# A change to a kernel

A Trainium2 kernel in Tile for eight cores. Each change is traced through the code before it is run; then its result is given, and at the end why.

## The inputs

From the reference program:

~~~python
kernel_name = 'mk_conv_seq_d2_conv_nchw64_a5f704'
~~~

The reference program's inputs, by name, type and shape, before any split over the cores:

~~~text
x: bfloat16 [8, 64, 64, 64]
L0_conv_wq: bfloat16 [64, 64]
L0_conv_bq: bfloat16 [64]
L0_conv_wk: bfloat16 [64, 64]
L0_conv_bk: bfloat16 [64]
L0_conv_wv: bfloat16 [64, 64]
L0_conv_bv: bfloat16 [64]
L1_conv_move1: bfloat16 [1, 64, 1, 1]
L1_conv_w1: bfloat16 [64, 64, 1, 1]
L1_conv_cb1: bfloat16 [64]
L1_conv_gamma1: bfloat16 [64]
L1_conv_beta1: bfloat16 [64]
L1_conv_rm1: bfloat16 [64]
L1_conv_rv1: bfloat16 [64]
L1_conv_move3: bfloat16 [1, 64, 1, 1]
L1_conv_w3: bfloat16 [64, 64, 3, 3]
L1_conv_cb3: bfloat16 [64]
L1_conv_gamma3: bfloat16 [64]
L1_conv_beta3: bfloat16 [64]
L1_conv_rm3: bfloat16 [64]
L1_conv_rv3: bfloat16 [64]
L1_conv_move5: bfloat16 [1, 64, 1, 1]
L1_conv_w5: bfloat16 [64, 64, 5, 5]
L1_conv_cb5: bfloat16 [64]
L1_conv_gamma5: bfloat16 [64]
L1_conv_beta5: bfloat16 [64]
L1_conv_rm5: bfloat16 [64]
L1_conv_rv5: bfloat16 [64]
L1_conv_gw: bfloat16 [64, 16]
L1_conv_gb: bfloat16 [64]
~~~

## The kernel

This version passes the check below.

~~~python
from concourse import mybir, bass, masks
from concourse.replica_groups import get_cc_xor_peer_info
F = mybir.ActivationFunctionType
A = mybir.AluOpType
AX = mybir.AxisListType
BF = mybir.dt.bfloat16
F32 = mybir.dt.float32
ET = mybir.EngineType
PADW = 68
BIG = 1e30
SEGS = [(0, 3, 3, 0)] + [(8 * g - 2, 8 * g + 2, 4, 256 * g - 64) for g in range(1, 7)] + [(54, 56, 2, 1728), (58, 61, 3, 1856)]
PIECES = [(0, 192, (0, 1)), (192, 256, (1, 2)), (448, 512, (2, 4)), (960, 768, (4, 7)), (1728, 320, (7, 9))]
QG = [(512 * i, 512) for i in range(7)] + [(3584, 256), (3840, 256)]
def input_shard_spec():
    return {"x": (("core_a", "core_b", "hbm"), None, None, None)}
def kernel(tc, ins, outs):
    nc = tc.nc
    with (
        tc.tile_pool(name="cst", bufs=1) as cst,
        tc.tile_pool(name="wk", bufs=2) as wk,
        tc.tile_pool(name="ex", bufs=8) as ex,
        tc.tile_pool(name="ps", bufs=3, space=bass.MemoryType.PSUM) as ps,
        tc.tile_pool(name="pa", bufs=1, space=bass.MemoryType.PSUM) as pa,
        tc.tile_pool(name="pm", bufs=1, space=bass.MemoryType.PSUM) as pm,
        tc.manual_schedule(engines={ET.PE, ET.Activation, ET.DVE}),
    ):
        def misc(name):
            return pm.tile([128, 512], F32, name=name, tag="misc")
        def psS():
            return ps.tile([128, 2, 512], F32, name="S", tag="S")
        mm = nc.tensor.matmul
        xr = ins["x"].rearrange("b c h w -> (b c) (h w)").rearrange("c (h t) -> h c t", h=2)
        X = cst.tile([128, 2048], BF, name="X")
        Wqk = cst.tile([64, 3, 64], BF, name="Wqk")
        nc.sync.dma_start(X[:, 0:1024], xr[:, :, 0:1024])
        nc.sync.dma_start(X[:, 1024:2048], xr[:, :, 1024:2048])
        nc.sync.dma_start(Wqk[:, 1, :], ins["L0_conv_wk"][:, :])
        nc.sync.dma_start(Wqk[:, 0, :], ins["L0_conv_wq"][:, :])
        idf = cst.tile([128, 128], F32, name="idf")
        masks.make_identity(nc, idf[:])
        nc.gpsimd.dma_start(Wqk[:, 2, :], ins["L0_conv_wv"][:, :])
        P = cst.tile([64, 32], BF, name="P")
        order = ["L0_conv_bq", "L0_conv_bv"]
        for n in ("cb", "gamma", "beta", "rm", "rv", "move"):
            order += [f"L1_conv_{n}{k}" for k in (1, 3, 5)]
        NT = {1: 1, 3: 9, 5: 25}
        WK = {k: cst.tile([64, 64, NT[k]], BF, name=f"WK{k}") for k in (1, 3, 5)}
        def ld_param(j):
            src = ins[order[j]]
            if len(src.shape) == 4:
                src = src.rearrange("a c h w -> (a h w c)")
            nc.sync.dma_start(P[:, j:j + 1], src[:, None])
        ld_param(0)
        for k in (5, 3, 1):
            nc.sync.dma_start(WK[k][:], ins[f"L1_conv_w{k}"].rearrange("o i a b -> o i (a b)"))
        for j in range(1, 20):
            ld_param(j)
        GD = cst.tile([64, 2, 64], BF, name="GD")
        nc.gpsimd.memset(GD[:], 0.0)
        for g in range(4):
            nc.sync.dma_start(P[g * 16:(g + 1) * 16, 20:21],
                              ins["L1_conv_gb"].rearrange("(j g) -> g j", g=4)[g, :, None])
        for g in range(4):
            for d in range(2):
                nc.sync.dma_start(GD[g * 16:(g + 1) * 16, d, g * 16:(g + 1) * 16], ins["L1_conv_gw"][g * 16:(g + 1) * 16, :])
        warm = cst.tile([128, 1], F32, name="warm")
        nc.vector.memset(warm[:], 0.0)
        nc.scalar.activation(warm[:], warm[:], F.Exp)
        wz = cst.tile([128, 512], BF, name="wz")
        nc.vector.memset(wz[:], 0.0)
        def warm_pe(n):
            mwz = psS()
            for _ in range(n):
                mm(mwz[:, 0, :], lhsT=wz[:, 0:128], rhs=wz[:], start=True, stop=True)
        warm_pe(8)
        AT = cst.tile([128, 2, 128], BF, name="AT")
        WV = cst.tile([128, 2, 64], BF, name="WV")
        g2 = cst.tile([128, 2], BF, name="g2")
        nc.vector.memset(AT[:], 0.0)
        nc.vector.memset(WV[:], 0.0)
        nc.vector.memset(g2[:], 0.0)
        id2 = cst.tile([128, 2, 128], BF, name="id2")
        nc.gpsimd.memset(id2[:], 0.0)
        idb = cst.tile([64, 64], BF, name="idb")
        idh = cst.tile([128, 128], BF, name="idh")
        onesr = cst.tile([1, 128], F32, name="onesr")
        nc.vector.memset(onesr[:], 1.0)
        V = cst.tile([128, 32, 65], BF, name="V")
        nc.gpsimd.memset(V[:, :, 64:65], 1.0)
        xs = cst.tile([128, 2], F32, name="xs")
        xm = cst.tile([128, 1], F32, name="xm")
        def xsum(q):
            xj = wk.tile([128, 1024], BF, name="xj")
            nc.vector.tensor_scalar(xj[:], X[:, q * 1024:(q + 1) * 1024], -1.0 / 4096.0, None, op0=A.mult, op1=A.add, accum_out=xs[:, q:q + 1])
        xsum(0)
        nc.vector.tensor_copy(idb[:], idf[0:64, 0:64])
        xsum(1)
        nc.vector.tensor_tensor(xm[:], xs[:, 0:1], xs[:, 1:2], op=A.add)
        mv = psS()
        for h in range(2):
            mm(mv[h * 64:h * 64 + 64, 0, 0:64], lhsT=Wqk[:, 2, :], rhs=idb[:], start=True, stop=True)
        mA = misc("mA")
        for h in range(2):
            mm(mA[h * 64:h * 64 + 64, 0:128], lhsT=Wqk[:, 0, :], rhs=Wqk[:, 1, :].unsqueeze(1).to_broadcast([64, 2, 64]), start=True, stop=True)
        AMf = cst.tile([128, 128], F32, name="AMf")
        nc.scalar.activation(AMf[:], mA[:, 0:128], F.Copy, scale=0.125)
        for h in range(2):
            nc.vector.tensor_scalar(AT[h * 64:h * 64 + 64, h, :], mA[h * 64:h * 64 + 64, 0:128], 0.125, None, op0=A.mult)
        for h in range(2):
            nc.vector.tensor_copy(WV[h * 64:h * 64 + 64, h, :], mv[h * 64:h * 64 + 64, 0, 0:64])
        warm_pe(2)
        tp0 = psS()
        mc = psS()
        mm(mc[:, 0, 0:1], lhsT=AMf[:], rhs=xm[:], start=True, stop=True)
        mm(tp0[:, 0, :], lhsT=AT[:, 0, :], rhs=X[:, 0:512], start=True, stop=True)
        c0 = cst.tile([128, 1], F32, name="c0")
        nc.vector.tensor_copy(c0[:], mc[:, 0, 0:1])
        T = cst.tile([128, 4096], BF, name="T")
        nc.scalar.activation(T[:, 0:512], tp0[:, 0, :], F.Identity, bias=c0[:])
        nc.vector.tensor_copy(idh[:], idf[:])
        warm_pe(2)
        def t_proj(i, n=2):
            tp = psS()
            for u in range(n):
                mm(tp[:, u, :], lhsT=AT[:, (i + u) // 4, :], rhs=X[:, ((i + u) % 4) * 512:((i + u) % 4) * 512 + 512], start=True, stop=True)
            nc.vector.tensor_scalar(T[:, i * 512:(i + n) * 512], tp[:, 0:n, :].rearrange("p u t -> p (u t)"), c0[:], None, op0=A.add)
        def v_proj(r):
            vp = psS()
            for b in range(8):
                j = r * 8 + b
                mm(vp[:, b // 4, (b % 4) * 128:(b % 4 + 1) * 128], lhsT=X[:, j * 128:(j + 1) * 128], rhs=WV[:].rearrange("p h c -> p (h c)"),
                   start=(b % 4 == 0), stop=(b % 4 == 3), skip_group_check=True)
            nc.vector.tensor_copy(V[:].rearrange("p (h j) c -> p j h c", h=2)[:, r * 8:r * 8 + 8, :, 0:64],
                                  vp[:].rearrange("p a (b h c) -> p (a b) h c", b=4, h=2))
        QD = cst.tile([128, 8], F32, name="QD")
        MV = cst.tile([128, 2], F32, name="MV")
        MB = cst.tile([128, 2], F32, name="MB")
        inv = cst.tile([64, 3], F32, name="inv")
        Q = cst.tile([64, 8], F32, name="Q")
        Pf = cst.tile([64, 21], F32, name="Pf")
        GW = cst.tile([128, 2, 4, 16], F32, name="GW")
        yc = cst.tile([128, 1], F32, name="yc")
        idf2 = cst.tile([64, 2, 64], F32, name="idf2")
        def pv(i):
            return Pf[:, 2 + 3 * i:5 + 3 * i]
        def params():
            for d in range(2):
                for h in range(2):
                    nc.gpsimd.tensor_copy(id2[h * 64:h * 64 + 64, h, d * 64:d * 64 + 64], idf[h * 64:h * 64 + 64, h * 64:h * 64 + 64])
                nc.gpsimd.tensor_copy(idf2[:, d, :], idf[0:64, 0:64])
            nc.gpsimd.tensor_copy(Pf[:], P[:, 0:21])
            hm = cst.tile([64, 3], F32, name="hm")
            nc.gpsimd.memset(hm[:], -0.5)
            t3 = cst.tile([64, 3], F32, name="t3")
            nc.gpsimd.tensor_scalar(t3[:], pv(4), 1e-5, None, op0=A.add)
            nc.gpsimd.tensor_tensor(inv[:], t3[:], hm[:], op=A.pow)
            nc.gpsimd.tensor_tensor(inv[:], inv[:], pv(1), op=A.mult)
            b3 = cst.tile([64, 3], F32, name="b3")
            nc.gpsimd.tensor_tensor(b3[:], pv(0), pv(3), op=A.subtract)
            nc.gpsimd.tensor_tensor(b3[:], b3[:], inv[:], op=A.mult)
            nc.gpsimd.tensor_tensor(b3[:], b3[:], pv(2), op=A.add)
            b1 = cst.tile([64, 1], F32, name="b1")
            nc.gpsimd.tensor_tensor(b1[:], b3[:, 0:1], b3[:, 1:2], op=A.add)
            nc.gpsimd.tensor_tensor(b1[:], b1[:], b3[:, 2:3], op=A.add)
            nc.gpsimd.tensor_scalar(Q[:, 0:1], b1[:], 0.5, None, op0=A.mult)
            nc.gpsimd.tensor_copy(Q[:, 1:4], pv(5))
            nc.gpsimd.tensor_scalar(Q[:, 4:5], Pf[:, 1:2], 2.0, None, op0=A.mult)
            nc.gpsimd.tensor_scalar(Q[:, 5:6], Pf[:, 20:21], 0.5, None, op0=A.mult)
        def params2():
            mq = misc("mq")
            mm(mq[:, 0:6], lhsT=idf2[:], rhs=Q[:, 0:6], start=True, stop=True)
            nc.vector.tensor_copy(QD[:, 0:6], mq[:, 0:6])
            nc.vector.tensor_copy(MV[0:64, 0:1], QD[0:64, 3:4])
            nc.vector.tensor_copy(MV[64:128, 0:1], QD[64:128, 2:3])
            nc.vector.tensor_copy(MV[0:64, 1:2], QD[0:64, 1:2])
            nc.vector.tensor_copy(MV[64:128, 1:2], QD[64:128, 3:4])
        def gate_w():
            mg = misc("mg")
            mm(mg[:, 0:64], lhsT=GD[:], rhs=idb[:], start=True, stop=True)
            for d in range(2):
                nc.vector.tensor_copy(GW[:, d, :, :], mg[:, 0:64].rearrange("p (j g) -> p g j", g=4))
        un = {}
        def un_g():
            mkq = misc("mkq")
            for h in range(2):
                mm(mkq[h * 64:h * 64 + 64, 0:1], lhsT=Wqk[:, 1, :], rhs=P[:, 0:1], start=True, stop=True)
            for h in range(2):
                nc.vector.scalar_tensor_tensor(g2[h * 64:h * 64 + 64, h:h + 1], c0[h * 64:h * 64 + 64, :], -8.0, mkq[h * 64:h * 64 + 64, 0:1], op0=A.mult, op1=A.add)
        def un_z():
            mz = misc("mz")
            for j in range(16):
                mm(mz[:, 2 * j:2 * j + 2], lhsT=X[:, j * 128:(j + 1) * 128], rhs=g2[:], start=(j == 0), stop=(j == 15), skip_group_check=True)
            z = cst.tile([128, 32], F32, name="z")
            nc.vector.tensor_copy(z[:], mz[:, 0:32])
            zm = cst.tile([128, 1], F32, name="zm")
            nc.vector.reduce_max(zm[:], z[:], axis=AX.X)
            un["z"], un["zm"] = z, zm
        def un_m():
            mzt = misc("mzt")
            mm(mzt[0:1, 0:128], lhsT=un["zm"][:], rhs=idf[:], start=True, stop=True)
            nzm = cst.tile([1, 1], F32, name="nzm")
            nc.vector.tensor_reduce(nzm[:], mzt[0:1, 0:128], axis=AX.X, op=A.max, negate=True)
            un["nzm"] = nzm
        def un_b():
            mzb = misc("mzb")
            mm(mzb[:, 0:1], lhsT=onesr[:], rhs=un["nzm"][:], start=True, stop=True)
            nzb = cst.tile([128, 1], F32, name="nzb")
            nc.vector.tensor_copy(nzb[:], mzb[:, 0:1])
            un["nzb"] = nzb
        def un_e():
            ez = cst.tile([128, 32], BF, name="ez")
            nc.scalar.activation(ez[:], un["z"][:], F.Exp, bias=un["nzb"][:])
            un["ez"] = ez
        def un_v():
            mu = misc("mu")
            for b in range(32):
                j, h = divmod(b, 2)
                mm(mu[0:1, 0:65], lhsT=un["ez"][:, b:b + 1], rhs=V[:, h * 16 + j, :], start=(b == 0), stop=(b == 31))
            ur = cst.tile([1, 2, 64], F32, name="ur")
            for d in range(2):
                nc.vector.tensor_copy(ur[:, d, :], mu[0:1, 0:64])
            us = cst.tile([1, 1], F32, name="us")
            nc.vector.reciprocal(us[:], mu[0:1, 64:65])
            un["ur"], un["us"] = ur, us
        def un_y():
            mub = misc("mub")
            mm(mub[:, 0:1], lhsT=un["ur"][:], rhs=un["us"][:], start=True, stop=True)
            nc.vector.tensor_tensor(yc[:], mub[:, 0:1], QD[:, 4:5], op=A.add)
            nc.vector.tensor_scalar(MB[:], MV[:], yc[:], None, op0=A.add)
        taps = []
        for dy in range(3):
            for dx in range(3):
                taps.append((0, dy, dx, (5, dy * 5 + dx), (3, dy * 3 + dx)))
        for dy, dx in [(0, 3), (1, 3), (2, 3), (3, 0), (3, 2), (4, 0), (4, 2)]:
            taps.append((1, dy, dx, (5, dy * 5 + dx), (5, dy * 5 + dx + 1)))
        taps.append((2, 2, 2, (1, 0), (5, 24)))
        taps.append((1, 3, 4, (5, 19), None))
        sc = cst.tile([64, 3], F32, name="sc")
        nmean = cst.tile([64, 3], F32, name="nmean")
        WS = cst.tile([64, 18, 2, 64], BF, name="WS")
        WC = cst.tile([128, 18, 64], BF, name="WC")
        SG = {}
        def w_abs(ki, k):
            nc.vector.tensor_reduce(sc[:, ki:ki + 1], WK[k][:].rearrange("o i t -> o (i t)"), axis=AX.X, op=A.add, apply_absolute_value=True)
        def w_mean(ki, k):
            SG[k] = cst.tile([64, 64, NT[k]], BF, name=f"SG{k}")
            nc.vector.tensor_scalar(SG[k][:].rearrange("o i t -> o (i t)"), WK[k][:].rearrange("o i t -> o (i t)"), -1.0 / (64 * NT[k]), None,
                                    op0=A.mult, op1=A.add, accum_out=nmean[:, ki:ki + 1])
        def w_sign(ki, k):
            zz = cst.tile([64, 64 * NT[k]], BF, name=f"Zw{k}")
            nc.vector.tensor_scalar(zz[:], WK[k][:].rearrange("o i t -> o (i t)"), nmean[:, ki:ki + 1], BIG, op0=A.add, op1=A.mult)
            nc.vector.tensor_scalar(SG[k][:].rearrange("o i t -> o (i t)"), zz[:], 1.0, -1.0, op0=A.min, op1=A.max)
        def w_scale():
            for ki, k in enumerate((1, 3, 5)):
                sgf = SG[k][:].rearrange("o i t -> o (i t)")
                nc.vector.scalar_tensor_tensor(sc[:, ki:ki + 1], sc[:, ki:ki + 1], 0.5 / (64 * NT[k]), inv[:, ki:ki + 1], op0=A.mult, op1=A.mult)
                nc.vector.tensor_scalar(sgf, sgf, sc[:, ki:ki + 1], None, op0=A.mult)
        def w_asm(lo, hi, eng):
            for s in range(lo, hi):
                for d, t in enumerate(taps[s][3:]):
                    if t is not None:
                        eng.tensor_copy(WS[:, s, d, :], SG[t[0]][:, :, t[1]])
                    else:
                        eng.memset(WS[:, s, d, :], 0.0)
        def w_prep(s0, n):
            mw = psS()[:].rearrange("p a c -> p (a c)")
            for s in range(n):
                mm(mw[:, s * 64:(s + 1) * 64], lhsT=WS[:, s0 + s, :, :], rhs=idb[:], start=(s % 8 == 0), stop=(s % 8 == 7 or s == n - 1), skip_group_check=True)
            nc.vector.tensor_copy(WC[:, s0:s0 + n, :], mw[:, 0:n * 64].rearrange("p (s c) -> p s c", s=n))
        B = []
        offs = [((2, 2), (1, 1)), ((2, 2), (2, 1)), ((2, 2), (0, 0))]
        for q in range(3):
            t = cst.tile([128, PADW, PADW], BF, name=f"B{q}")
            nc.gpsimd.memset(t[:], 0.0)
            B.append(t)
        Yc = cst.tile([128, 2048], F32, name="Yc")
        SC = cst.tile([128, 2048], F32, name="SC")
        acc = cst.tile([128, 9], F32, name="acc")
        def norm(qi, av, direct=False):
            q0, qn = QG[qi]
            nb = qn // 128
            O = av[:, 0:nb * 65].rearrange("p (b c) -> p b c", b=nb)
            if not direct:
                Os = wk.tile([128, 4, 65], F32, name="O")
                nc.vector.tensor_copy(Os[:, 0:nb, :], O)
                O = Os[:, 0:nb, :]
            rc = wk.tile([128, 4], F32, name="rc")
            nc.vector.reciprocal(rc[:, 0:nb], O[:, :, 64])
            On = wk.tile([128, 4, 64], F32, name="On")
            nc.vector.tensor_tensor(On[:, 0:nb, :], O[:, :, 0:64], rc[:, 0:nb].unsqueeze(2).to_broadcast([128, nb, 64]), op=A.mult)
            H = wk.tile([128, 2, 4, 2, 64], BF, name="H")
            dup = On[:, 0:nb, :].unsqueeze(2).to_broadcast([128, nb, 2, 64])
            nc.vector.tensor_copy(H[:, 0, 0:nb, :, :], dup)
            nc.vector.tensor_tensor(H[:, 1, 0:nb, :, :], dup, H[:, 0, 0:nb, :, :], op=A.subtract)
            return H
        def y_init(qi, ys):
            q0, qn = QG[qi]
            h, t0 = divmod(q0, 2048)
            for t in ys:
                mm(t[:, 0:qn], lhsT=id2[:, h, :], rhs=X[:, t0:t0 + qn], start=True, stop=False, skip_group_check=True)
        def transp(qi, H, y0=None):
            q0, qn = QG[qi]
            nb = qn // 128
            ys = y0 or [misc("yp")]
            yp = ys[0]
            if y0 is None:
                y_init(qi, ys)
            for t in ys[::-1]:
                for b in range(nb):
                    for e in range(2):
                        mm(t[:, b * 128:(b + 1) * 128], lhsT=H[:, e, b, :, :], rhs=idh[:], start=False, stop=(b == nb - 1 and e == 1), skip_group_check=True)
            Yd = wk.tile([128, 512], F32, name="Yd")
            r0, nr = q0 // 64, qn // 64
            Z = wk.tile([128, 2, 512], BF, name="Z")
            def bmap(q, d):
                oy, ox = offs[q][d]
                return B[q][d * 64:d * 64 + 64, oy + r0:oy + r0 + nr, ox:ox + 64]
            def sgn(q, d, z):
                nc.vector.tensor_scalar(bmap(q, d), Z[d * 64:d * 64 + 64, z, 0:qn].rearrange("p (r c) -> p r c", c=64), 1.0, -1.0, op0=A.min, op1=A.max)
            def sgn_act(q, d, z):
                nc.scalar.activation(bmap(q, d), ys[1][d * 64:d * 64 + 64, 0:qn].rearrange("p (r c) -> p r c", c=64), F.Sign, bias=MB[d * 64:d * 64 + 64, z:z + 1])
            if y0:
                sgn_act(0, 1, 0)
                sgn_act(1, 1, 1)
                sgn_act(2, 1, 1)
                sgn_act(2, 0, 1)
                nc.vector.tensor_scalar(Z[:, 0, 0:qn], yp[:, 0:qn], MB[:, 0:1], BIG, op0=A.add, op1=A.mult)
                sgn(0, 0, 0)
                sgn(1, 0, 0)
                nc.vector.tensor_scalar(Yd[:, 0:qn], yp[:, 0:qn], yc[:], None, op0=A.add)
            else:
                nc.vector.tensor_scalar(Yd[:, 0:qn], yp[:, 0:qn], yc[:], None, op0=A.add)
                for q in range(2):
                    nc.vector.tensor_scalar(Z[:, q, 0:qn], Yd[:, 0:qn], MV[:, q:q + 1], BIG, op0=A.add, op1=A.mult)
                for q, d, z in ((0, 0, 0), (0, 1, 0), (1, 0, 0), (1, 1, 1), (2, 0, 1), (2, 1, 1)):
                    sgn(q, d, z)
            for (ra, rb, n, col) in SEGS:
                for d, rr in enumerate((ra, rb)):
                    lo, hi = max(r0, rr), min(r0 + nr, rr + n)
                    if lo < hi:
                        nc.gpsimd.tensor_copy(Yc[d * 64:d * 64 + 64, col + (lo - rr) * 64:col + (hi - rr) * 64],
                                              Yd[d * 64:d * 64 + 64, (lo - r0) * 64:(hi - r0) * 64])
        cvp = {}
        def conv(k, lo, hi):
            ra, rb, n, col = SEGS[k]
            w = n * 64
            if lo == 0:
                cvp[k] = misc("cv")
            for s in range(lo, hi):
                q, dy, dx, _, _ = taps[s]
                for d, rr in enumerate((ra, rb)):
                    mm(cvp[k][d * 64:d * 64 + 64, 0:w], lhsT=WC[:, s, :], rhs=B[q][:, rr + dy:rr + dy + n, dx:dx + 64],
                       start=(s == 0), stop=(s == 17), skip_group_check=True)
            if hi == 18:
                nc.vector.tensor_scalar(SC[:, col:col + w], cvp[k][:, 0:w], QD[:, 0:1], None, op0=A.add, op1=A.add, accum_out=acc[:, k:k + 1])
                nc.gpsimd.tensor_tensor(Yc[:, col:col + w], Yc[:, col:col + w], SC[:, col:col + w], op=A.add)
        tiles = []
        for qi, (q0, qn) in enumerate(QG):
            per = 512 // qn
            for jj in range(16 // per):
                tiles.append((qi, [jj * per + u for u in range(per)], jj == 0, jj == 16 // per - 1))
        avs, Es, Ons = {}, {}, {}
        def do_s(t):
            qi, js, _, _ = tiles[t]
            q0, qn = QG[qi]
            S = psS()
            for u, j in enumerate(js):
                for h in range(2):
                    mm(S[:, h, u * qn:(u + 1) * qn], lhsT=X[h * 64:h * 64 + 64, j * 128:(j + 1) * 128], rhs=T[h * 64:h * 64 + 64, q0:q0 + qn],
                       start=(u == 0), stop=(u == len(js) - 1), skip_group_check=True)
            E = ex.tile([128, 2, 512], BF, name="E", tag="E")
            nc.scalar.activation(E[:], S[:], F.Exp)
            Es[t] = E
        def do_av(t):
            qi, js, first, last = tiles[t]
            q0, qn = QG[qi]
            nb = qn // 128
            E = Es.pop(t)
            if first:
                avs[qi] = pa.tile([128, 512], F32, name="av", tag="av")
            for h in range(2):
                for u, j in enumerate(js):
                    for b in range(nb):
                        mm(avs[qi][:, b * 65:(b + 1) * 65], lhsT=E[:, h, u * qn + b * 128:u * qn + (b + 1) * 128], rhs=V[:, h * 16 + j, :],
                           start=(first and h == 0 and u == 0 and b == 0), stop=(last and h == 1 and u == len(js) - 1 and b == nb - 1), skip_group_check=True)
            if last:
                Ons[qi] = norm(qi, avs[qi], direct=(qi == 8))
        bg = {}
        def at(p, f, *a):
            bg.setdefault(p, []).append((f, a))
        at(2, un_g)
        at(3, t_proj, 1)
        at(4, un_z)
        at(4, w_abs, 2, 5)
        at(5, w_mean, 2, 5)
        at(6, un_m)
        at(6, w_sign, 2, 5)
        at(7, un_b)
        at(7, t_proj, 3)
        at(7, params)
        at(8, un_e)
        at(8, w_abs, 1, 3)
        at(8, w_mean, 1, 3)
        at(9, w_sign, 1, 3)
        at(9, w_abs, 0, 1)
        at(9, w_mean, 0, 1)
        at(9, w_sign, 0, 1)
        at(10, un_v)
        at(10, w_scale)
        at(10, w_asm, 9, 18, nc.gpsimd)
        at(11, params2)
        at(11, t_proj, 5)
        at(11, w_asm, 0, 9, nc.vector)
        at(12, un_y)
        at(14, w_prep, 0, 16)
        at(15, w_prep, 16, 2)
        at(15, gate_w)
        at(16, lambda: transp(0, Ons[0]))
        at(18, conv, 0, 0, 9)
        at(19, conv, 0, 9, 18)
        at(20, lambda: transp(1, Ons[1]))
        at(21, t_proj, 7, 1)
        for u in range(3):
            at(22 + 2 * u, conv, 1, 6 * u, 6 * u + 6)
        for g in range(2, 7):
            at(8 * g + (10 if g == 6 else 11), lambda g=g: transp(g, Ons[g]))
            for u in range(3):
                at(59.5 + u if g == 6 else 8 * g + 13 + 2 * u, conv, g, 6 * u, 6 * u + 6)
        at(62, lambda: transp(7, Ons[7]))
        nav = 0
        for p in range(64):
            do_s(2 * p)
            do_s(2 * p + 1)
            if p < 2:
                v_proj(p)
            for f, a in bg.get(p, ()):
                f(*a)
            upto = 2 * p - 2 if p < 56 else 2 * p
            while nav < upto:
                do_av(nav)
                nav += 1
            for f, a in bg.get(p + 0.5, ()):
                f(*a)
        do_av(126)
        do_av(127)
        y8 = [psS()[:, 0, :], psS()[:, 0, :]]
        y_init(8, y8)
        conv(7, 0, 18)
        gs = cst.tile([128, 2], F32, name="gs")
        nc.vector.reduce_sum(gs[:, 0:1], acc[:, 0:8], axis=AX.X)
        gwf = GW[:].rearrange("p d g j -> p (d g j)")
        transp(8, Ons[8], y8)
        warm_pe(2)
        mgt = pa.tile([128, 512], F32, name="mgt", tag="av")
        mm(mgt[:, 0:1], lhsT=gwf, rhs=gs[:, 0:1], start=True, stop=False)
        conv(8, 0, 18)
        mm(mgt[:, 0:1], lhsT=gwf, rhs=acc[:, 8:9], start=False, stop=True)
        gt = cst.tile([128, 1], F32, name="gt")
        nc.scalar.activation(gt[:], mgt[:, 0:1], F.Tanh, bias=QD[:, 5:6], scale=1.0 / 4096.0)
        mine = cst.tile([128, 2048], BF, name="mine")
        every = cst.tile([128, 8, 2048], BF, name="every")
        for c, n, _ in PIECES:
            nc.vector.scalar_tensor_tensor(mine[:, c:c + n], SC[:, c:c + n], gt[:], Yc[:, c:c + n], op0=A.mult, op1=A.add)
        out = outs[0].rearrange("b c h w -> c b (h w)")
        def store(k, b0, src, engs):
            nb = src.shape[1]
            lo, hi = PIECES[k][2]
            for i in range(lo, hi):
                ra, rb, n, col = SEGS[i]
                for d, rr in enumerate((ra, rb)):
                    engs[d].dma_start(out[:, b0:b0 + nb, rr * 64:(rr + n) * 64], src[d * 64:d * 64 + 64, :, col:col + n * 64])
        def store_own():
            engs = [nc.sync, nc.scalar, nc.gpsimd, nc.gpsimd, nc.sync, nc.scalar] + [nc.gpsimd] * 6
            for lo, hi in ((0, 1), (1, 2), (2, 4), (4, 7), (7, 8), (8, 9)):
                for d in range(2):
                    rr, n, col = SEGS[lo][d], SEGS[lo][2], SEGS[lo][3]
                    k = hi - lo
                    dst, src = out[:, 0, rr * 64:(rr + n) * 64], mine[d * 64:d * 64 + 64, col:col + k * n * 64]
                    if k > 1:
                        dst = out[:, 0, rr * 64:rr * 64 + (2 * k - 1) * 256 + (1 - d) * 256].rearrange("c (g t) -> c g t", t=256)[:, 0:2 * k - 1:2, :]
                        src = src.rearrange("c (g t) -> c g t", t=256)
                    engs.pop(0).dma_start(dst, src)
        with tc.collective(replica_groups=[list(range(8))], shared_outs=[every[:]], sems=5) as cc:
            for arm in tc.SwitchCoreId([ET.Pool, ET.SP, ET.Activation], n=128):
                r = arm.logical % 8
                if r == 0:
                    cc.wait_entry_barrier(synchronizes=[every[:]])
                    store_own()
                    for k, (c, n, _) in enumerate(PIECES):
                        tot = 0
                        for q in range(1, 8):
                            tot += bin(get_cc_xor_peer_info(arm.logical + q, q).peer_dma_mask).count("1")
                        cc.wait_inc(cc.sems[k], tot, acquire=[every[:, :, c:c + n]])
                        store(k, 1, every[:, 1:8, :], (nc.sync, nc.scalar))
                else:
                    peer = get_cc_xor_peer_info(arm.logical, r)
                    for k, (c, n, _) in enumerate(PIECES):
                        cc.remote_dma(every[:, r, c:c + n], mine[:, c:c + n], remote_sem=cc.sems[k], pid=peer.peer_pid,
                                      routing_id=peer.peer_routing_id, dma_engine_mask=peer.peer_dma_mask)
~~~

## The check

Each version is built for the chip and then run in the instruction-level simulator with its race detector on. The run must end, and the outputs must be finite and agree with the reference within bounds. A version can fail by a data race, a semaphore race, a deadlock, NaN or inf, wrong values, a read of memory that it has not written, or a refusal by the build. The simulator fills memory that was never written with NaN and refuses most reads of bytes that still belong to an earlier tile. Tile gives a tile its slot at its first write; tiles of one tag take their slots in the order in which the code first writes them, while other ready work may be reordered; a deadlock over slots is found when the kernel is built.

## Change 1, to the kernel above

~~~diff
--- before.py
+++ after.py
@@ -227,6 +227,36 @@
             mm(mub[:, 0:1], lhsT=un["ur"][:], rhs=un["us"][:], start=True, stop=True)
             nc.vector.tensor_tensor(yc[:], mub[:, 0:1], QD[:, 4:5], op=A.add)
             nc.vector.tensor_scalar(MB[:], MV[:], yc[:], None, op0=A.add)
+        xq = cst.tile([128, 2048], BF, name="xq")
+        tq = cst.tile([128, 2048], BF, name="tq")
+        ind = cst.tile([128, 2], BF, name="ind")
+        rc2 = cst.tile([128, 2], F32, name="rc2")
+        flag = cst.tile([1, 1], mybir.dt.int32, name="flag")
+        def sq_x():
+            nc.gpsimd.memset(ind[:], 0.0)
+            for h in range(2):
+                nc.gpsimd.memset(ind[h * 64:h * 64 + 64, h:h + 1], 1.0)
+            nc.gpsimd.tensor_tensor(xq[:], X[:], X[:], op=A.mult)
+        def sq_t():
+            for h in range(2):
+                th = T[h * 64:h * 64 + 64, h * 2048:h * 2048 + 2048]
+                nc.gpsimd.tensor_tensor(tq[h * 64:h * 64 + 64, :], th, th, op=A.mult)
+        def rc_norm():
+            mr = misc("mr")
+            for u, src in enumerate((xq, tq)):
+                for j in range(16):
+                    mm(mr[:, u * 32 + 2 * j:u * 32 + 2 * j + 2], lhsT=src[:, j * 128:(j + 1) * 128], rhs=ind[:],
+                       start=(u == 0 and j == 0), stop=(u == 1 and j == 15), skip_group_check=True)
+            nc.vector.reduce_max(rc2[:], mr[:, 0:64].rearrange("p (u j) -> p u j", u=2), axis=AX.X)
+        def rc_flag():
+            mr = misc("mr2")
+            for u in range(2):
+                mm(mr[0:1, u * 128:(u + 1) * 128], lhsT=rc2[:, u:u + 1], rhs=idf[:], start=(u == 0), stop=(u == 1), skip_group_check=True)
+            r2 = cst.tile([1, 2], F32, name="r2")
+            nc.vector.reduce_max(r2[:], mr[0:1, 0:256].rearrange("p (u j) -> p u j", u=2), axis=AX.X)
+            nc.vector.tensor_tensor(r2[:, 0:1], r2[:, 0:1], r2[:, 1:2], op=A.mult)
+            nc.vector.tensor_scalar(r2[:, 0:1], r2[:, 0:1], 3600.0, 0.0, op0=A.is_le, op1=A.is_equal)
+            nc.vector.tensor_copy(flag[:], r2[:, 0:1])
         taps = []
         for dy in range(3):
             for dx in range(3):
@@ -360,14 +390,18 @@
             for jj in range(16 // per):
                 tiles.append((qi, [jj * per + u for u in range(per)], jj == 0, jj == 16 // per - 1))
         avs, Es, Ons = {}, {}, {}
-        def do_s(t):
+        def do_s(t, nm=None):
             qi, js, _, _ = tiles[t]
             q0, qn = QG[qi]
             S = psS()
             for u, j in enumerate(js):
                 for h in range(2):
                     mm(S[:, h, u * qn:(u + 1) * qn], lhsT=X[h * 64:h * 64 + 64, j * 128:(j + 1) * 128], rhs=T[h * 64:h * 64 + 64, q0:q0 + qn],
-                       start=(u == 0), stop=(u == len(js) - 1), skip_group_check=True)
+                       start=(u == 0), stop=(u == len(js) - 1 and nm is None), skip_group_check=True)
+            if nm is not None:
+                for h in range(2):
+                    for u in range(len(js)):
+                        mm(S[:, h, u * qn:(u + 1) * qn], lhsT=nm[1][:], rhs=nm[0][:, q0:q0 + qn], start=False, stop=(u == len(js) - 1), skip_group_check=True)
             E = ex.tile([128, 2, 512], BF, name="E", tag="E")
             nc.scalar.activation(E[:], S[:], F.Exp)
             Es[t] = E
@@ -385,6 +419,31 @@
                            start=(first and h == 0 and u == 0 and b == 0), stop=(last and h == 1 and u == len(js) - 1 and b == nb - 1), skip_group_check=True)
             if last:
                 Ons[qi] = norm(qi, avs[qi], direct=(qi == 8))
+        def safe_attention():
+            nmc = cst.tile([128, 32], F32, name="nmc")
+            nmr = cst.tile([1, 4096], BF, name="nmr")
+            ones = cst.tile([1, 128], BF, name="ones")
+            nc.vector.memset(ones[:], 1.0)
+            for b in range(32):
+                m4 = wk.tile([128, 4], F32, name="m4")
+                for j in range(4):
+                    S = psS()
+                    for h in range(2):
+                        mm(S[:, h, :], lhsT=T[h * 64:h * 64 + 64, b * 128:(b + 1) * 128], rhs=X[h * 64:h * 64 + 64, j * 512:(j + 1) * 512], start=True, stop=True)
+                    nc.vector.reduce_max(m4[:, j:j + 1], S[:].rearrange("p a c -> p (a c)"), axis=AX.X)
+                nc.vector.tensor_reduce(nmc[:, b:b + 1], m4[:], axis=AX.X, op=A.max, negate=True)
+            for b in range(0, 32, 4):
+                mt = misc("mt")
+                for u in range(4):
+                    mm(mt[0:1, u * 128:(u + 1) * 128], lhsT=nmc[:, b + u:b + u + 1], rhs=idf[:], start=(u == 0), stop=(u == 3), skip_group_check=True)
+                nc.vector.tensor_copy(nmr[:, b * 128:(b + 4) * 128], mt[0:1, :])
+            for t, (qi, _, _, last) in enumerate(tiles):
+                do_s(t, (nmr, ones))
+                do_av(t)
+                if last:
+                    transp(qi, Ons[qi])
+            for k in range(9):
+                conv(k, 0, 18)
         bg = {}
         def at(p, f, *a):
             bg.setdefault(p, []).append((f, a))
@@ -420,6 +479,10 @@
         at(19, conv, 0, 9, 18)
         at(20, lambda: transp(1, Ons[1]))
         at(21, t_proj, 7, 1)
+        at(8, sq_x)
+        at(22, sq_t)
+        at(26.5, rc_norm)
+        at(34.5, rc_flag)
         for u in range(3):
             at(22 + 2 * u, conv, 1, 6 * u, 6 * u + 6)
         for g in range(2, 7):
@@ -451,9 +514,14 @@
         gwf = GW[:].rearrange("p d g j -> p (d g j)")
         transp(8, Ons[8], y8)
         warm_pe(2)
-        mgt = pa.tile([128, 512], F32, name="mgt", tag="av")
+        mgt = psS()[:, 0, :]
         mm(mgt[:, 0:1], lhsT=gwf, rhs=gs[:, 0:1], start=True, stop=False)
         conv(8, 0, 18)
+        rv = nc.values_load(flag[0:1, 0:1], engines=[ET.PE, ET.Activation, ET.DVE, ET.Pool], min_val=0, max_val=1)
+        with tc.If(rv > 0):
+            safe_attention()
+            nc.vector.reduce_sum(gs[:, 0:1], acc[:, 0:8], axis=AX.X)
+            mm(mgt[:, 0:1], lhsT=gwf, rhs=gs[:, 0:1], start=True, stop=False)
         mm(mgt[:, 0:1], lhsT=gwf, rhs=acc[:, 8:9], start=False, stop=True)
         gt = cst.tile([128, 1], F32, name="gt")
         nc.scalar.activation(gt[:], mgt[:, 0:1], F.Tanh, bias=QD[:, 5:6], scale=1.0 / 4096.0)
~~~

### Trace

1. Hunks in order.
 - Hunk 1: new `cst` tiles `xq`, `tq`, `ind`, `rc2`, `flag`, and functions `sq_x`, `sq_t` (Pool), `rc_norm`, `rc_flag` (PE and DVE, tag `misc`).
 - Hunk 2: `do_s` gains `nm`, which adds K=1 matmuls into S.
 - Hunk 3: `safe_attention`, with `nmc`, `nmr`, `ones`, `m4` and tags S, misc, av, E.
 - Hunk 4: four `at` entries at 8, 22, 26.5 and 34.5.
 - Hunk 5: `mgt` moves from tag av to tag S; `values_load` and a `tc.If` stand before the second gate matmul.

2. Space. Growth per partition: `xq` 4096, `tq` 4096, `nmr` 8192 (one row, but reserved on all partitions), and under 1 KiB for the rest, so about 17 KiB. The large old tiles are B 27744, `every` 32768, E 16384, Yc and SC 16384, T 8192, the `wk` tags about 20 KiB, weights about 20 KiB and X 4096. With the small ones they come to about 158 KiB. The new total near 175 KiB is well under the roughly 208 KiB usable. PSUM pools are unchanged: 3×2 + 1 + 1 = 8 banks.

3. Who writes `xq` and `ind` before the read? `sq_x` at p=8 clears `ind`, then sets rows 0-63 of column 0 and rows 64-127 of column 1. It squares all of X, loaded by the first two DMAs. Operands are SBUF only, so Pool is legal. Every byte is written by p=8 and first read at 26.5.

4. Is T complete for `sq_t` at p=22? T columns 0:512 come from the activation on `tp0`. `t_proj(1)` gives 512:1536, `t_proj(3)` 1536:2560, `t_proj(5)` 2560:3584, and `t_proj(7,1)` at p=21 gives 3584:4096. `sq_t` reads rows 0-63 of columns 0:2048 and rows 64-127 of 2048:4096, and writes all 2048 columns of `tq` on both halves. Tile orders Pool after these ACT and DVE writes. Nothing is left unwritten.

5. `rc_norm`. For u=0, j=0 it writes columns 0:2 with `start`; u=0, j=15 writes 30:32; u=1, j=0 writes 32:34; u=1, j=15 writes 62:64. Do the later matmuls without `start` add to stale data? The Trainium skill's PSUM page says the first flagged matmul clears the bits of the whole 2 KiB bank, so each disjoint column is overwritten. M is 128, so all quadrants are covered. The reduce reads 64 columns as [128,2,32] into `rc2` [128,2]; shapes agree.

6. Could the single `misc` slot deadlock at 26.5? Program order around it is `conv(1,12,18)` at 26, which ends with the SC read, then `mr`, then `transp(2)` at 27. At 34.5: `conv(2,12,18)` at 33, then `mr2`, then `transp(3)` at 35. Neither lands between a conv's first and last piece, so no live `cv` tile is spanned. PE may wait there for `sq_t`, which itself needs only T from p≤21. No cycle forms.

7. `rc_flag`. Two fp32 matmuls, K=128, M=1, N=128, fill columns 0:128 and 128:256 of row 0; u=1 finds clear bits and overwrites. `r2` gets two maxima, their product goes to column 0, then `is_le 3600` and `is_equal 0` give 1 only above the bound. The copy converts to int32 in `flag`. `misc("mr2")` is read only on row 0, which was written.

8. `mgt` in tag S. First-write order is y8[0], y8[1], the `warm_pe` tile, then `mgt`. The y8 pair is last read by `transp(8)` on ACT and DVE, already issued before, so a slot frees. `mgt` lives until the Tanh after the If. Inside, `safe_attention` writes 128 S tiles for the maxima and more for `do_s`. Is one slot pinned a deadlock? Slots are taken from a free pool, so two slots remain and each inner S is read before the next but one needs it. A strictly cyclic allocator would behave otherwise, but the description of a free pool does not support that.

9. Tag av in the If. Formerly `mgt` held it; now the inner `avs[qi]` tiles do. Each is released by `norm` at the tile's `last`, and the outer av of group 8 is released by its `norm(..., direct=True)`. Tag misc: outer `cv` of `conv(8)` is read by DVE before the If; inner `mt`, `yp`, `cv` run one after another. E: one `do_s` then one `do_av`, so one live tile against eight slots.

10. Values on the two paths. Not taken: `mgt` column 0 has the first matmul with `start=True`, then `acc[:,8:9]` added; `gs` came from `acc[:,0:8]`, so the sum equals the old one. Nothing else writes that bank. Taken: `gs` is redone, on the chip `start=True` overwrites the old partial, and the last matmul adds the new `acc` column 8. Yc is recopied by `transp` before each conv adds SC, so there is no double add. The B interiors are rewritten and borders stay zero.

11. `do_s` with `nm`. `ones` [1,128] against `nmr` [1,qn] adds minus the row maximum to each query column. For qn=256, u=0 and u=1 land in 0:256 and 256:512 of bank h after the score matmuls set those bits, so the result accumulates. `nmr` is written for 8 blocks of 512, all 4096. In the normal loop `nm is None` and stop is as before.

12. Engines of the branch. The body uses PE, ACT, DVE and Pool (`transp` and `conv` issue Pool copies and adds to Yc). `engines=[ET.PE, ET.Activation, ET.DVE, ET.Pool]` names all four, and no DMA is inside. Does anything outside pass the branch early? `mine` on DVE reads SC, `gt` and Yc afterwards, and Tile supplies the Pool-to-DVE wait. How the builder treats SP at this If, or the If within `manual_schedule`, is not printed, so no fault is drawn from it.

13. Would the branch be taken? The old code ran `F.Exp` without a maximum and passed, which suggests moderate scores. If it is taken, steps 10 and 11 show the same function computed on the chip.

14. Weighing. No place gives a certain fault. The riskiest new access is `mgt` held in tag S across the whole If, closed by the y8 readers having been issued before it and by free-pool slots leaving two for the inner loop. Remaining doubt is the builder's handling of the If. The forecast is a pass.

Verdict before the run: it passes the check (chance of passing: 71 in 100).

### Result

The version passed the check.

## Why change 1 passed

A near version deadlocked:

~~~text
concourse.bass_interp.DeadlockException: Deadlock detected!
Tile av_3537 (needed by I-3538, InstMatmult from kernel.py::418) is waiting for a slot of tag 'av' (without tag= or offset=, a tile's tag is its name) of pool 'pa' (bufs=1); all of that tag's slots are held by mgt_2847.
If the tiles on a line above must be live at the same time, raise bufs= for their tag or give some of them another tag.
Core 0, ins I-3539, InstMatmult from kernel.py::418 deadlocked waiting for instruction I-3538, InstMatmult from kernel.py::418 to start in instruction I-3539
[cut]
~~~

From that version to this one:

~~~diff
--- before.py
+++ after.py
@@ -515,5 +515,5 @@
         transp(8, Ons[8], y8)
         warm_pe(2)
-        mgt = pa.tile([128, 512], F32, name="mgt", tag="av")
+        mgt = psS()[:, 0, :]
         mm(mgt[:, 0:1], lhsT=gwf, rhs=gs[:, 0:1], start=True, stop=False)
         conv(8, 0, 18)
~~~

The place most likely to break is the gate tile. `mgt` is written before `tc.If(rv > 0)` and again after it, and the Tanh reads it last, so its slot is held through the whole branch.

The branch calls `safe_attention()`, whose `do_av` needs `avs[qi] = pa.tile([128, 512], F32, name="av", tag="av")` from a pool with `bufs=1`. In the near version `mgt` sat in that tag. The message names the pair: `av_3537`, needed by I-3538, waits while all slots are held by `mgt_2847`. The holder needs the matmul after the branch, and the branch needs the slot.

`mgt = psS()[:, 0, :]` moves the holder to pool `ps`, `bufs=3`. Two S slots stay for the branch. There each maxima tile goes to `reduce_max` and each score tile to one `Exp`, and here two suffice. The outer av tile is already read by `norm(..., direct=(qi == 8))`.

`misc` and E tiles turn over in the branch without an outer holder after `conv(8, 0, 18)` is read. The rule is in the message: tiles that must be live together need separate slots. Whether the test inputs took the branch is not printed.

On a chip. No chip run of this version is shown, and a pass in the simulator leaves that open.

The trace in hindsight. Steps 8 and 9 decided it: `mgt` pins one of three S slots, and the av slot is free for the inner `avs[qi]`. Recounts agree: 32×4 = 128 maxima tiles, 3×2 + 1 + 1 = 8 banks, and 4096 + 4096 + 8192 bytes of new large tiles.

Step 12 left open how the builder treats SP and the If under `manual_schedule`; the pass settles that it builds. Step 13's "suggests moderate scores" is a guess about the inputs, and the branch's numerics remain not run as far as the page shows. Step 8's aside on a cyclic allocator was not needed.

When a conditional body is added between two uses of a PSUM tile, look at that tile's tag: a `bufs=1` tag cannot be held across a body that writes another tile of that tag.
